# A change to a kernel

A Trainium2 kernel in raw Bass. Each change is traced through the code before it is run; then its result is given, and at the end why.

## The inputs

From the reference program:

~~~python
kernel_name = 'mk_decoder_preln_d2_seqx_r8_9c5384'
~~~

The reference program's inputs, by name, type and shape:

~~~text
x: float32 [16, 56, 256]
ctx_1024: float32 [16, 1500, 128]
L0_attn_Wq: float32 [256, 256]
L0_attn_bq: float32 [256]
L0_attn_Wk: float32 [256, 256]
L0_attn_bk: float32 [256]
L0_attn_Wv: float32 [256, 256]
L0_attn_bv: float32 [256]
L0_attn_Wo: float32 [256, 256]
L0_attn_bo: float32 [256]
L0_attn_alibi_slopes: float32 [16]
L0_xattn_Wq: float32 [256, 2048]
L0_xattn_Wk: float32 [128, 2048]
L0_xattn_Wv: float32 [128, 2048]
L0_xattn_Wo: float32 [2048, 256]
L0_xattn_gq: float32 [128]
L0_xattn_gk: float32 [128]
L0_ffn_factors: float32 [8, 256, 256]
L0_ffn_bias: float32 [256]
L1_attn_W_Q: float32 [256, 256]
L1_attn_W_K: float32 [128, 256]
L1_attn_W_V: float32 [128, 256]
L1_attn_W_O: float32 [256, 256]
L1_xattn_Wq: float32 [256, 256]
L1_xattn_bq: float32 [256]
L1_xattn_Wk: float32 [128, 256]
L1_xattn_bk: float32 [256]
L1_xattn_Wv: float32 [128, 256]
L1_xattn_bv: float32 [256]
L1_xattn_Wkv_dca: float32 [128, 512]
L1_xattn_bkv_dca: float32 [512]
L1_xattn_qn_w: float32 [16]
L1_xattn_qn_b: float32 [16]
L1_xattn_kn_w: float32 [16]
L1_xattn_kn_b: float32 [16]
L1_xattn_kn_dca_w: float32 [16]
L1_xattn_kn_dca_b: float32 [16]
L1_xattn_Wo: float32 [256, 256]
L1_xattn_bo: float32 [256]
L1_ffn_gate_w: float32 [16, 256]
L1_ffn_w1: float32 [16, 64, 256]
L1_ffn_w2: float32 [16, 256, 64]
L1_ffn_w3: float32 [16, 64, 256]
L1_ffn_ws_gate: float32 [256, 256]
L1_ffn_ws_up: float32 [256, 256]
L1_ffn_ws_down: float32 [256, 256]
L1_ffn_shared_gate_w: float32 [1, 256]
~~~

## The kernel

This version passes the check below. Parts that the changes do not touch are left out, as marked.

~~~python
from contextlib import ExitStack
import numpy as np
import concourse.bass as bass
from concourse import mybir
from concourse.alu_op_type import AluOpType as ALU
ACT = mybir.ActivationFunctionType
AX = mybir.AxisListType
F32 = mybir.dt.float32
F32R = mybir.dt.float32r
U32 = mybir.dt.uint32
P = 128
B, S, D = 16, 56, 256
R = 2 * S
NT = B // 2
G = 2
SL = 64
H, HD = 16, 16
HM = 8
KC = D // P
# ... lines 20 to 24 left out
NDCA = 16
XD = 128
E, FI = 16, 64
FA = E * FI + D
EW = FA // FI
CHUNK = 3
CREDIT = 6
ACC = [8, 0, 0] + [8] * (CT - 3)
# ... lines 33 to 43 left out
class Step:
    def __init__(self, sem, n=1):
        self.sem, self.n = sem, n
    def credit(self, eng):
        eng.sem_inc(self.sem, CREDIT * self.n)
    def done(self, index):
        return (index + 1 + CREDIT) * self.n
def wait(eng, step, index):
    eng.wait_ge(step.sem, step.done(index))
# ... lines 53 to 69 left out
def build(nc, a, out):
    ctx = ExitStack()
    with ctx:
# ... lines 73 to 77 left out
        def step(name, n=1):
            s = Step(sem(name), n)
            by_engine[name.split("_")[0]].append(s)
            return s
        PS = ctx.enter_context(nc.psum_tensor("PS", [P, 8, 512], F32))
        x = sb("x", [P, NT, D])
        ident = sb("ident", [P, P])
# ... lines 85 to 91 left out
        eidx = sb("eidx", [P, E])
# ... lines 93 to 106 left out
        lnst = sb("lnst", [P, G, 6])
        lnmv = sb("lnmv", [P, G, 2])
        lnve = sb("lnve", [P, G])
        lnrs = sb("lnrs", [P, G])
        xn = sb("xn", [P, G, D])
        xT = sb("xT", [P, G, KC, R])
# ... lines 113 to 119 left out
        def region(start, size):
            used[start] = 0
            def take(*shape):
                n = int(np.prod(shape))
                at = start + used[start]
# ... lines 125 to 143 left out
        th = take(G, FA)
        hm = take(G, FA)
        hT = take(G, FA // P, R)
        lg = take(G, H + 1)
        le = take(G, H)
        lm = take(G, 1)
        top = take(G, 8)
        topi = sb("topi", [P, G, 8], U32)
        topf = take(G, 8)
        tw = take(G, 4)
        hot = take(G, 2, E)
        comb = take(G, EW)
# ... lines 156 to 158 left out
        w13 = take(KC, 2, FA)
        w2 = take(FA // P, D)
        wr = take(KC, E + 1)
# ... lines 162 to 250 left out
        sp_out = sem("sp_out")
        pool_init = sem("pool_init")
        pe_beat, dve_beat, pool_beat = sem("pe_beat"), sem("dve_beat"), sem("pool_beat")
        dve_setup = sem("dve_setup")
        dve_x = step("dve_x")
        dve_stats, dve_aggr, dve_xn = step("dve_stats"), step("dve_aggr"), step("dve_xn")
        pool_ve, pool_rs = step("pool_ve"), step("pool_rs")
        pe_xT, act_xT = step("pe_xT"), step("act_xT")
        pe_y = step("pe_y")
# ... lines 260 to 293 left out
        act_q1, dve_q1m, dve_kmd = step("act_q1"), step("dve_q1m", 2), step("dve_kmd", 2)
        act_yh, pe_vd, dve_vd = sem("act_yh"), sem("pe_vd"), sem("dve_vd")
        pe_k1, act_k1c, act_k1s, dve_k1ss = step("pe_k1"), step("act_k1c"), step("act_k1s"), step("dve_k1ss")
        pool_k1v, pool_k1r, dve_k1n, pe_k1T, act_k1T = (
            step("pool_k1v"), step("pool_k1r"), step("dve_k1n"), step("pe_k1T"), step("act_k1T"))
        act_v, pe_zs, dve_zr = step("act_v"), step("pe_zs"), step("dve_zr")
        act_scrap = step("act_scrap")
        act_t = step("act_t")
        sp_moe = sem("sp_moe")
# ... lines 303 to 310 stand in the diff
        @block.sync
        def _(sp):
            for s in by_engine["sp"]:
                s.credit(sp)
            sp.dma_start(x[0:R, :, :], a["x"].rearrange("(j r) c -> r j c", r=R)).then_inc(sp_x, 16)
            for dst, name in ((ident, "ident"), (wq0, "wq0"), (wk0, "wk0"), (wv0, "wv0"), (bqk0, "bqk0")):
                sp.dma_start(dst[:], a[name]).then_inc(sp_w0, 16)
            sp.dma_start(bv0, a["bv0"]).then_inc(sp_w0, 16)
            for dst, name in ((hmask, "hmask"), (causal, "causal"), (rel, "rel"), (zsel, "zsel"), (wo0, "wo0"), (cosT, "cosT"), (sinT, "sinT"), (eidx, "eidx")):
                sp.dma_start(dst[:], a[name]).then_inc(sp_w0, 16)
            sp.dma_start(rows[0:P:32, :], a["rows"]).then_inc(sp_w0, 16)
            sp.dma_start(slopes[:, :], a["slopes"].partition_broadcast(P)).then_inc(sp_w0, 16)
            for dst, name in ((wq_x0, "wq_x0"), (wkT_x0, "wkT_x0"), (wvT_x0, "wvT_x0"), (wo_x0, "wo_x0"),
                              (wk_x0, "wk_x0"), (gqk, "gqk"), (lncol, "lncol"), (bvcol, "bvcol")):
                sp.dma_start(dst[:], a[name]).then_inc(sp_wx0, 16)
            def context(X):
                def part(b, c):
                    span = slice(c * CHUNK * CR, (c + 1) * CHUNK * CR)
                    sp.dma_start(cxT[:, span], a["ctxT"][b, :, span]).then_inc(sp_cxT[c].sem, 16)
                def part_rows(b, c):
                    span = slice(c * CHUNK * CR, (c + 1) * CHUNK * CR)
                    sp.dma_start(cxn[0:CR, c * CHUNK:(c + 1) * CHUNK, :],
                                 a["ctx"][b, span, :].rearrange("(t r) c -> r t c", r=CR)).then_inc(sp_cxn[c].sem, 16)
                def parts(b):
                    for c in range(CT // CHUNK):
                        wait(sp, act_chi, (X * B + b - 1) * (CT // CHUNK) + c)
                        wait(sp, dve_clo, (X * B + b - 1) * (CT // CHUNK) + c)
                        part(b, c)
                def parts_rows(b):
                    for c in range(CT // CHUNK):
                        wait(sp, pe_pv, (X * B + b - 1) * CT + CHUNK * c + CHUNK - 1)
# ... lines 342 to 348 left out
                with loop(sp, 1, B - 1) as b:
# ... lines 350 to 354 left out
            wait(sp, pe_qt, 4 * NT - 1)
            context(0)
            wait(sp, dve_ot, B - 1)
            sp.dma_start(factors, a["factors"]).then_inc(sp_fac, 16)
            for dst, name in ((wq_x1, "wq_x1"), (wkv_d, "wkv_d"), (wo_x1, "wo_x1"), (ydT, "ydT"),
                              (wk_x1, "wk_x1"), (wv_x1, "wv_x1")):
                sp.dma_start(dst, a[name]).then_inc(sp_wx1, 16)
            for dst, name in ((bq_x1, "bq_x1"), (bkv_d, "bkv_d"), (bk_x1[:, :], "bk_x1")):
                sp.dma_start(dst, a[name].partition_broadcast(P)).then_inc(sp_wx1, 16)
            for dst, name in ((wq1, "wq1"), (wk1, "wk1"), (wv1, "wv1"), (wo1, "wo1")):
                sp.dma_start(dst, a[name]).then_inc(sp_w1, 16)
            wait(sp, pe_y, NT + 2 * ROWS_AT[3] + 1)
            sp.dma_start(wop_a, a["wop_x1"][:, 0:3]).then_inc(sp_wop, 16)
            sp.wait_ge(act_whi, 4)
            sp.wait_ge(dve_wlo, 2)
            sp.dma_start(wop_x1[3], a["wop_x1"][:, 3]).then_inc(sp_wop, 16)
            wait(sp, dve_x, 5 * NT - 1)
            context(1)
# ... lines 373 to 381 stand in the diff
                s.credit(pe)
            def norm_T(js, L, bank=0):
                for g, j in enumerate(js):
                    wait(pe, dve_xn, L + j)
                    wait(pe, act_xT, L + j - 1)
                    for k in range(KC):
                        ins = pe.transpose(PS[:, bank, k * R:(k + 1) * R], xn[0:R, g, k * P:(k + 1) * P],
                                           ident[0:R, 0:R])
                    ins.then_inc(pe_xT.sem, 1)
            def project(left, right, row, bank, ready=None):
                if row is not None:
                    at = slice(32 * row, 32 * row + 1)
                    pe.matmul(PS[0:R, bank, 0:D], ones[at, 0:R], rows[at, :], start=True, stop=False)
                if ready is not None:
                    wait(pe, *ready)
                for n, (le, ri) in enumerate(zip(left, right)):
                    ins = pe.matmul(PS[0:R, bank, 0:D], le, ri, start=(row is None and n == 0), stop=(n == len(left) - 1))
                ins.then_inc(pe_y.sem, 1)
            def self_scores(js, U, J, ready):
                for g, j in enumerate(js):
# ... lines 402 to 404 left out
                    wait(pe, dve_x, J + j - G)
# ... lines 406 to 451 left out
            def front_0(js):
                norm_T(js, 0)
                for g, j in enumerate(js):
                    wait(pe, act_xT, j)
# ... lines 456 to 468 left out
            def tiles(i, more):
                js = [i * G + g for g in range(G)]
                self_scores(js, 0, 0, [(act_q, 0), (dve_km0, 0)])
                self_values(js, wv0, D)
                if more:
                    front_0([j + G for j in js])
                else:
                    norm_T(range(G), NT)
                self_probabilities_T(js, 0, lambda j: (dve_p, j))
                self_weighted(js, 0)
                context_out(js, 0, SA, wo0, 0)
# ... lines 480 to 644 left out
            def tiles(i, more):
                js = [i * G + g for g in range(G)]
                def between():
                    if more:
                        norm_T([j + G for j in js], NT)
# ... lines 650 to 703 left out
            def front_1(js, first):
                norm_T(js, 2 * NT + 6 if first else 3 * NT)
                L = 2 * NT + 6 if first else 3 * NT
# ... lines 707 to 761 left out
            wait(pe, dve_x, 3 * NT - 1)
            def dca_queries(js):
                norm_T(js, 4 * NT)
                for g, j in enumerate(js):
                    wait(pe, act_xT, 4 * NT + j)
# ... lines 767 to 777 left out
            def tiles(i, more):
                js = [i * G + g for g in range(G)]
                self_scores(js, NT, 3 * NT, [(dve_km1, 0)])
                self_values(js, wv1, P)
                if more:
                    front_1([j + G for j in js], False)
                else:
                    dca_queries(range(G))
                self_probabilities_T(js, NT, lambda j: (act_e, NT + j))
                self_weighted(js, NT)
                context_out(js, NT, SA, wo1, None)
                if not more:
                    dca_queries_T(range(G))
# ... lines 791 to 793 left out
            def tiles(i, more):
                js = [i * G + g for g in range(G)]
                for g, j in enumerate(js):
                    wait(pe, act_q1, j)
                    wait(pe, dve_kmd, j)
                    wait(pe, dve_x, 4 * NT + j - G)
                    for b in range(2):
                        for m in range(KC):
                            at = m * HM * NDCA
                            ins = pe.matmul(PS[SL * b:SL * b + SL, S_BANKS[g][0], at:at + HM * NDCA],
                                            DCA.qT[:, g, m, S * b:S * b + SL], DCA.Km[:, g, b, m], start=True, stop=True,
                                            skip_group_check=True)
# ... lines 806 to 808 left out
                for g, j in enumerate(js):
                    wait(pe, act_e, 2 * NT + j)
                    wait(pe, act_cT, 2 * NT + j - G)
                    for m in range(KC):
                        ins = pe.transpose(PS[:, S_BANKS[g][1], m * P:(m + 1) * P], DCA.Z[:, g, m * P:(m + 1) * P], ident[:, :])
                    ins.then_inc(pe_pTd.sem, 1)
                for g, j in enumerate(js):
                    wait(pe, act_pTd, j)
                    for b in range(2):
                        for m in range(KC):
                            ins = pe.matmul(PS[SL * b:SL * b + SL, S_BANKS[g][0], m * HM * HV:(m + 1) * HM * HV],
                                            DCA.PT[:, g, m, SL * b:SL * b + SL], DCA.va[:, 2 * j + b, m, :],
                                            start=True, stop=True, skip_group_check=True)
# ... lines 822 to 829 left out
            pe.wait_ge(dve_wlo, 3)
            wait(pe, dve_x, 5 * NT - 1)
            pe.wait_ge(pool_init, 19)
            pe.matmul(PS[:, 4, 0:QW], ident[:, :], un, start=True, stop=True)
            cross_attention(1)
            pe.wait_ge(sp_wop, 2 * 16)
            for j in range(NT):
                wait(pe, dve_ot, B + 2 * j + 1)
                wait(pe, dve_x, 5 * NT + j - 2)
# ... lines 839 to 895 stand in the diff
                s.credit(act)
            def norm_T(js, L, to=xT, bank=0):
                for g, j in enumerate(js):
                    wait(act, pe_xT, L + j)
                    act.copy(to[:, g], PS[:, bank, 0:KC * R].rearrange("p (k r) -> p k r", k=KC))\
                       .then_inc(act_xT.sem, 1)
            def self_values(js, U, pairs):
                for g, j in enumerate(js):
                    wait(act, pe_v, U + j)
                    for e in range(2):
                        at = slice(SL * e, SL * e + S)
                        v = PS[at, Q_BANKS[g], 0:2 * pairs * HD].rearrange("p (b a d) -> p b a d", b=2, a=pairs)
                        ins = act.copy(SA.va[at, g, :, 0:pairs, e * HV:e * HV + HD], v)
                    ins.then_inc(act_va.sem, 1)
            def self_exponentials(js, U, scale):
                for g, j in enumerate(js):
                    z = SA.Z[:, g, :, 0:S]
                    wait(act, dve_z, U + j)
                    if U == 0:
                        act.activation(z, z, ACT.Tanh, scale=1.0 / (30.0 * HD ** 0.5)).then_inc(act_tanh.sem, 1)
                        wait(act, act_tanh, j)
                    act.activation(z, z, ACT.Exp, scale=30.0 if U == 0 else scale).then_inc(act_e.sem, 1)
            def self_probabilities_T(js, U):
                for g, j in enumerate(js):
                    for n in range(2):
                        act.wait_ge(pe_pT.sem, pe_pT.done(U + j) - 1 + n)
                        act.copy(SA.PT[:, g, 4 * n:4 * n + 4, :], PS[:, S_BANKS[g][n], :].rearrange("p (h q) -> p h q", h=4))\
                           .then_inc(act_pT.sem, 1)
            def context_out(js, U, V, bias):
                for g, j in enumerate(js):
# ... lines 926 to 931 left out
                    else:
                        act.copy(to, c).then_inc(act_cT.sem, 1)
# ... lines 934 to 940 left out
            def tiles(i, more):
                js = [i * G + g for g in range(G)]
                after = [j + G for j in js]
                self_values(js, 0, PAIRS)
                if more:
                    norm_T(after, 0)
                else:
                    norm_T(range(G), NT)
                self_exponentials(js, 0, None)
                if more:
                    queries_0(after)
                self_probabilities_T(js, 0)
                context_out(js, 0, SA, bv0)
# ... lines 954 to 963 left out
            def squares(b, t, half):
                K = b * CT + t
                for n in (0, 1) if half == 0 else (2, 3):
# ... lines 967 to 971 left out
                    else:
                        wait(act, pool_vek, K - 2)
                        done = b * sum(ACC) + sum(ACC[:t]) + 4 * (n // 2)
# ... lines 975 to 1101 left out
            def tiles(i, more):
                js = [i * G + g for g in range(G)]
                def between():
                    if more:
                        norm_T([j + G for j in js], NT)
                for u in range(4 * G + 2):
                    if u < 4 * G:
                        n, k4 = u % 4, 4 * js[0] + u
                        wait(act, pe_qx, k4)
                        wait(act, dve_ssa, k4 - 4)
                        act.activation(sq_a[0:R, n * 512:(n + 1) * 512], PS[0:R, 1 + n, :], ACT.Square)\
                           .then_inc(act_sqa.sem, 1)
                    if u == 4 * G:
                        between()
                    if u >= 2:
                        n, k4 = (u - 2) % 4, 4 * js[0] + u - 2
                        wait(act, pe_qhT, k4)
                        wait(act, pe_qt, k4 - 4)
                        act.copy(qhT[:, 4 * n:4 * n + 4, :], PS[:, 5 + n % 2, 0:4 * R].rearrange("p (h r) -> p h r", h=4))\
                           .then_inc(act_qhT.sem, 1)
# ... lines 1122 to 1132 left out
            act.copy(y_heads.rearrange("p b (h t) -> p b h t", h=HM),
                     ydT.rearrange("p (b t) -> p b t", b=B).unsqueeze(2).broadcast_to([P, B, HM, NDCA])).then_inc(act_yh, 1)
# ... lines 1135 to 1139 left out
            act.copy(w_hi[:, 0:D], wk_x1).then_inc(act_whi, 1)
            act.wait_ge(dve_setup, 22)
            act.copy(b_hi, bk_x1[0:1, :]).then_inc(act_whi, 1)
            act.copy(ones_r, ones[0:1, :]).then_inc(act_whi, 1)
# ... lines 1144 to 1147 left out
            for n in range(2):
                act.wait_ge(pe_kdT, n + 1)
                act.activation(kTd[:, :, n * P:(n + 1) * P], PS[:, 1, 0:KC * P].rearrange("p (m r) -> p m r", m=KC),
                               ACT.Identity, scale=lncol[:, 4:5], bias=lncol[:, 5:6]).then_inc(act_kd, 1)
# ... lines 1152 to 1158 left out
            def dca_queries_T(js):
                for g, j in enumerate(js):
                    wait(act, pe_q1T, j)
                    wait(act, dve_q1m, j - G)
                    act.activation(DCA.qT[:, g, :, 0:R], PS[:, Q_BANKS[g], 0:KC * R].rearrange("p (m r) -> p m r", m=KC),
                                   ACT.Identity, scale=lncol[:, 0:1], bias=lncol[:, 1:2]).then_inc(act_q1.sem, 1)
            def tiles(i, more):
                js = [i * G + g for g in range(G)]
                self_values(js, NT, PAIRS // 2)
                if more:
                    norm_T([j + G for j in js], 3 * NT)
                else:
                    norm_T(range(G), 4 * NT)
                self_exponentials(js, NT, D ** -0.5)
                if not more:
                    dca_query_squares(range(G))
                self_probabilities_T(js, NT)
                context_out(js, NT, SA, None)
                if not more:
                    dca_queries_T(range(G))
            with loop(act, 0, NT // G - 1) as i:
                tiles(i, True)
            tiles(NT // G - 1, False)
            def tiles(i, more):
                js = [i * G + g for g in range(G)]
                after = [j + G for j in js]
                if more:
                    norm_T(after, 4 * NT)
                for g, j in enumerate(js):
                    wait(act, dve_z, 2 * NT + j)
                    act.activation(DCA.Z[:, g, :], DCA.Z[:, g, :], ACT.Exp, scale=HD ** -0.5).then_inc(act_e.sem, 1)
                for g, j in enumerate(js):
                    wait(act, pe_pTd, j)
                    act.copy(DCA.PT[:, g], PS[:, S_BANKS[g][1], 0:KC * P].rearrange("p (m q) -> p m q", m=KC))\
                       .then_inc(act_pTd.sem, 1)
                if more:
                    dca_query_squares(after)
                context_out(js, 2 * NT, DCA, bvcol)
                if more:
                    dca_queries_T(after)
            with loop(act, 0, NT // G - 1) as i:
                tiles(i, True)
# ... lines 1201 to 1230 stand in the diff
                s.credit(dve)
            def norm(js, L, J):
                for g, j in enumerate(js):
                    if J > 0:
                        wait(dve, dve_x, J - NT + j)
                    dve.bn_stats(lnst[0:R, g, :], x[0:R, j, :]).then_inc(dve_stats.sem, 1)
                for g, j in enumerate(js):
                    wait(dve, dve_stats, L + j)
                    dve.sem_inc(dve_beat, 1)
                    dve.bn_aggr(lnmv[0:R, g, :], lnst[0:R, g, :]).then_inc(dve_aggr.sem, 1)
                for g, j in enumerate(js):
                    wait(dve, pool_rs, L + j)
                    wait(dve, pe_xT, L + j - G)
                    dve.tensor_scalar(xn[0:R, g, :], x[0:R, j, :], lnmv[0:R, g, 0:1], lnrs[0:R, g:g + 1],
                                      ALU.subtract, ALU.mult).then_inc(dve_xn.sem, 1)
            def head_sel(T):
                return hmask[:, :].unsqueeze(2).broadcast_to([P, HM, T])
            def less_largest(js, U, V, banks, largest, z):
                for g, j in enumerate(js):
                    s = banks(g).rearrange("p m (h t) -> p m h t", h=HM)
                    wait(dve, pe_s, U + j)
                    top_of = largest[:, g, :].rearrange("p (m h) -> p m h", m=KC)
                    dve.tensor_reduce(top_of, s, AX.X, ALU.max).then_inc(dve_mx.sem, 1)
                    wait(dve, dve_mx, U - NT + j)
                    dve.tensor_tensor(z(g), s, top_of.unsqueeze(3).broadcast_to([P, KC, HM, V.T]), ALU.subtract)\
                       .then_inc(dve_z.sem, 1)
            def normal_context(js, U, V):
                for g, j in enumerate(js):
                    wait(dve, pe_o, U + j)
                    o = PS[:, S_BANKS[g][0], 0:H * HV].rearrange("p (h d) -> p h d", h=H)
                    dve.reciprocal(V.rc[:, g, :], o[:, :, HD]).then_inc(dve_rc.sem, 1)
                    wait(dve, dve_rc, U + j)
                    if U == NT:
                        dve.tensor_tensor(V.cx[:, g, :].rearrange("p (h m d) -> p m h d", h=HM, m=KC),
                                          o[:, :, 0:HD].rearrange("p (m h) d -> p m h d", m=KC),
                                          V.rc[:, g, :].rearrange("p (m h) -> p m h", m=KC).unsqueeze(3)
                                          .broadcast_to([P, KC, HM, HD]), ALU.mult).then_inc(dve_cx.sem, 1)
# ... lines 1268 to 1273 left out
            def add_rows(js, J, banks=(2, 2)):
                for g, j in enumerate(js):
                    wait(dve, pe_y, J + j)
                    dve.tensor_tensor(x[0:R, j, :], x[0:R, j, :], PS[0:R, banks[g], 0:D], ALU.add).then_inc(dve_x.sem, 1)
# ... lines 1278 to 1281 left out
            dve.tensor_tensor(abias[:, :, :], rel[:, :].unsqueeze(1).broadcast_to([P, H, S]),
                              slopes[:, :].unsqueeze(2).broadcast_to([P, H, S]), ALU.mult).then_inc(dve_setup, 1)
# ... lines 1284 to 1293 left out
            def tiles(i, more):
                js = [i * G + g for g in range(G)]
                after = [j + G for j in js]
                if more:
                    norm(after, 0, 0)
                else:
                    norm(range(G), NT, NT)
                for g, j in enumerate(js):
                    wait(dve, pe_s, j)
                    dve.tensor_tensor(SA.Z[:, g, :, 0:S].rearrange("p (m h) t -> p m h t", m=KC),
                                      self_banks(g).rearrange("p m (h t) -> p m h t", h=HM),
                                      abias[:, :, :].rearrange("p (m h) t -> p m h t", m=KC), ALU.add).then_inc(dve_z.sem, 1)
                for g, j in enumerate(js):
                    wait(dve, act_e, j)
                    z = SA.Z[:, g, :, 0:S]
                    dve.tensor_tensor(z, z, causal[:, :].unsqueeze(1).broadcast_to([P, H, S]), ALU.mult)\
                       .then_inc(dve_p.sem, 1)
                if more:
                    masked_keys_0(after)
                normal_context(js, 0, SA)
                add_rows(js, 0, banks=(3, 6))
# ... lines 1315 to 1485 left out
            def tiles(i, more):
                js = [i * G + g for g in range(G)]
                def between():
                    if more:
                        norm([j + G for j in js], NT, NT)
# ... lines 1491 to 1585 left out
            def rotate(js):
                for g, j in enumerate(js):
# ... lines 1588 to 1596 left out
                    dve.tensor_tensor(SA.qT[:, g, :, 0:R], rope[:, 0], rope[:, 1], ALU.add).then_inc(dve_qk1.sem, 1)
                    dve.tensor_tensor(rope[:, 2, 0], rope[:, 2, 0], rope[:, 2, 1], ALU.add).then_inc(dve_qk1.sem, 1)
                    wait(dve, dve_qk1, j)
                    for b in range(2):
                        dve.tensor_tensor(SA.Km[:, g, b, 0].rearrange("p (h t) -> p h t", h=HM),
                                          rope[:, 2, 0, b * S:(b + 1) * S].unsqueeze(1).broadcast_to([P, HM, S]),
                                          head_sel(S), ALU.mult).then_inc(dve_km1.sem, 1)
# ... lines 1604 to 1606 left out
            def dca_query_sums(js):
                for g, j in enumerate(js):
                    wait(dve, pe_q1, j)
                    dve.tensor_tensor(qs[0:R, g, :], PS[0:R, Q_BANKS[g], 0:D], bq_x1[0:R, :], ALU.add).then_inc(dve_qs.sem, 1)
# ... lines 1611 to 1614 left out
            def dca_normal_queries(js):
                for g, j in enumerate(js):
                    wait(dve, pool_q1r, j)
                    q = qs[0:R, g, :].rearrange("p (h d) -> p h d", h=H)
                    dve.tensor_tensor(q, q, spread(rs1a[0:R, g, :], R, HD), ALU.mult).then_inc(dve_q1n.sem, 1)
# ... lines 1620 to 1627 left out
            def tiles(i, more):
                js = [i * G + g for g in range(G)]
                after = [j + G for j in js]
                if more:
                    wait(dve, dve_x, 3 * NT - 1)
                    norm(after, 3 * NT, 0)
                else:
                    norm(range(G), 4 * NT, 4 * NT)
                less_largest(js, NT, SA, self_banks, SA.mx, lambda g: SA.Z[:, g, :, 0:S].rearrange("p (m h) t -> p m h t", m=KC))
                if more:
                    rotate(after)
                else:
                    dca_query_sums(range(G))
                normal_context(js, NT, SA)
                if not more:
                    dca_normal_queries(range(G))
                    dve.wait_ge(act_kd, 4)
                    dca_masked_keys(range(G))
                add_rows(js, 3 * NT, banks=(3, 6))
# ... lines 1647 to 1649 left out
            def tiles(i, more):
                js = [i * G + g for g in range(G)]
                after = [j + G for j in js]
                if more:
                    norm(after, 4 * NT, 4 * NT)
# ... lines 1655 to 1659 left out
                for g, j in enumerate(js):
                    wait(dve, act_q1, j)
                    for m in range(KC):
                        dve.tensor_tensor(Qall[:, bass.ds(2 * j, 2), m].rearrange("p b (h s) -> p b h s", h=HM),
                                          DCA.qT[:, g, m, 0:R].rearrange("p (b s) -> p b s", b=2).unsqueeze(2)
                                          .broadcast_to([P, 2, HM, S]),
                                          hmask[:, :].unsqueeze(1).unsqueeze(3).broadcast_to([P, 2, HM, S]), ALU.mult)\
                           .then_inc(dve_q1m.sem, 1)
                if more:
                    dca_normal_queries(after)
                    dca_masked_keys(after)
                add_rows(js, 4 * NT, banks=(3, 6))
            with loop(dve, 0, NT // G - 1) as i:
                tiles(i, True)
            tiles(NT // G - 1, False)
            dve.wait_ge(pool_init, 14)
# ... lines 1676 to 1742 stand in the diff
                s.credit(pool)
            pool.memset(nhalf[:, :], -0.5).then_inc(pool_init, 1)
            pool.memset(ones[:, :], 1.0).then_inc(pool_init, 1)
            def clear_self(count):
                pool.memset(SA.qT, 0.0).then_inc(pool_init, 1)
                pool.memset(SA.va, 0.0).then_inc(pool_init, 1)
                pool.memset(SA.Z[:, :, :, S:SL], 0.0).then_inc(pool_init, 1)
                pool.wait_ge(pool_init, count)
                pool.memset(SA.va[0:SL, :, :, :, HD:HV], 1.0).then_inc(pool_init, 1)
                pool.wait_ge(pool_init, count + 1)
# ... lines 1753 to 1755 left out
            def norm(js, L, eps):
                for g, j in enumerate(js):
                    wait(pool, dve_aggr, L + j)
                    pool.sem_inc(pool_beat, 1)
                    pool.tensor_scalar(lnve[0:R, g:g + 1], lnmv[0:R, g, 1:2], eps, None, ALU.add).then_inc(pool_ve.sem, 1)
                    wait(pool, pool_ve, L + j)
                    pool.tensor_tensor(lnrs[0:R, g:g + 1], lnve[0:R, g:g + 1], nhalf[0:R, 0:1], ALU.pow)\
                        .then_inc(pool_rs.sem, 1)
            with loop(pool, 0, NT // G) as i:
                norm([i * G + g for g in range(G)], 0, 1e-5)
            norm(range(G), NT, 1e-5)
            def key_norms(b, t):
# ... lines 1768 to 1771 left out
                pool.sem_inc(pool_beat, 1)
# ... lines 1773 to 1777 left out
            def less_maximum(X, b, t):
# ... lines 1779 to 1788 left out
                pool.tensor_tensor(s, s, Mb[0:n_rows, DIFF[X]:], ALU.subtract).then_inc(pool_d.sem, 1)
            def key_norms_1(b, t):
# ... lines 1791 to 1793 left out
                pool.sem_inc(pool_beat, 1)
# ... lines 1795 to 1809 left out
            def stage_outputs(j):
# ... lines 1811 to 1813 left out
                else:
                    wait(pool, pe_y, NT + 2 * ROWS_AT[j // G - 1] + g)
                pool.sem_inc(pool_beat, 1)
# ... lines 1817 to 1881 left out
def layout(v):
# ... lines 1883 to 1920 left out
    out.update(
# ... lines 1922 to 1925 left out
        w13=np.stack([chunks(np.concatenate([f[e].reshape(E * FI, D), f[w]]).T)
                      for e, w in (("L1_ffn_w1", "L1_ffn_ws_gate"), ("L1_ffn_w3", "L1_ffn_ws_up"))], axis=2),
        w2=chunks(np.concatenate([f["L1_ffn_w2"].transpose(0, 2, 1).reshape(E * FI, D), f["L1_ffn_ws_down"].T])),
        wr=chunks(np.concatenate([f["L1_ffn_gate_w"], f["L1_ffn_shared_gate_w"]]).T),
# ... lines 1930 to 1939 left out
    out.update(
        ident=np.eye(P, dtype=np.float32),
# ... lines 1942 to 1945 left out
        eidx=np.broadcast_to(np.arange(E, dtype=np.float32), (P, E)),
# ... lines 1947 to 1961 left out
~~~

## The check

Each version is built for the chip and then run in the instruction-level simulator with its race detector on. The run must end, and the outputs must be finite and agree with the reference within bounds. A version can fail by a data race, a semaphore race, a deadlock, NaN or inf, wrong values, a read of memory that it has not written, or a refusal by the build. The simulator fills memory that was never written with NaN and refuses most reads of bytes that still belong to an earlier tile. The race detector takes semaphore waits and drains, with what follows from them, as order. Queue order serves between TensorE's matmuls and transposes, except in the row-tile case below; on another engine it does not order a compute instruction's write after an earlier compute instruction's read, whatever the distance. It also counts as data races, when nothing orders them, two engines on one PSUM bank and 32-partition quadrant, reads included; two matmuls from different row tiles of one tiling mode into one bank and quadrant; and two Pool instructions in which different Q7 cores both read or both write the same 16 partitions, the cores being counted from each operand's start partition. A wait on an engine's compute instruction covers its earlier compute instructions. Most reads of SBUF or PSUM bytes last written under another tensor's name are refused, padding included.

## Change 1, to the kernel above

~~~diff
--- before.py
+++ after.py
@@ -303,8 +303,8 @@
         pe_lg, dve_lg, dve_lm, dve_le, act_le = step("pe_lg"), step("dve_lg"), step("dve_lm"), step("dve_le"), step("act_le", 2)
         dve_top, dve_topi, dve_topf, dve_tw, dve_hot, dve_comb = (
             step("dve_top"), step("dve_topi"), step("dve_topf"), step("dve_tw", 3), step("dve_hot", 2), step("dve_comb", 2))
-        pe_h, act_th, dve_h, pe_hT, act_hT, dve_hT = (
-            step("pe_h"), step("act_th"), step("dve_h", 3), step("pe_hT"), step("act_hT"), step("dve_hT"))
+        pe_h, act_th, dve_h, pe_hT, act_hT = (
+            step("pe_h", 2), step("act_th"), step("dve_h", 3), step("pe_hT", 3), step("act_hT", 3))
         def loop(eng, start, end):
             return nc.Fori(start, end, 1, engines=bass.OrderedEngineSet([eng.engine]), hint_back_edge=True)
         block = ctx.enter_context(nc.Block())
@@ -373,9 +373,10 @@
             wait(sp, dve_ot, 2 * B - 1)
             for dst, name in ((w13, "w13"), (w2, "w2"), (wr, "wr")):
                 sp.dma_start(dst, a[name]).then_inc(sp_moe, 16)
-            wait(sp, dve_x, 7 * NT - 1)
-            sp.dma_start(out.rearrange("(j r) c -> r j c", r=R), x[0:R, :, :]).then_inc(sp_out, 16)
-            sp.wait_ge(sp_out, 16)
+            for j in range(1, NT, G):
+                wait(sp, dve_x, 6 * NT + j)
+                sp.dma_start(out.rearrange("(j r) c -> r j c", r=R)[:, j - 1:j + 1], x[0:R, j - 1:j + 1, :]).then_inc(sp_out, 16)
+            sp.wait_ge(sp_out, 16 * NT // G)
         @block.tensor
         def _(pe):
             for s in by_engine["pe"]:
@@ -839,57 +840,55 @@
                 project([Qall[:, 2 * j, 0, r * R:(r + 1) * R] for r in range(4)], wop_x1, None, 2 + j % 2)
             pe.wait_ge(sp_moe, 3 * 16)
             wait(pe, dve_x, 6 * NT - 1)
-            def tiles(i, more):
-                js = [i * G + g for g in range(G)]
-                def between():
-                    if more:
-                        norm_T([j + G for j in js], 5 * NT)
-                for g, j in enumerate(js):
-                    wait(pe, act_xT, 5 * NT + j)
-                    wait(pe, dve_lg, j - 1)
-                    wait(pe, dve_hT, i * G - 1)
-                    for k in range(KC):
-                        ins = pe.matmul(PS[0:R, 7, 0:E + 1], xT[:, g, k], wr[:, k, :], start=(k == 0), stop=(k == KC - 1))
-                    ins.then_inc(pe_lg.sem, 1)
-                for g, j in enumerate(js):
-                    wait(pe, dve_x, 6 * NT + i * G - 1)
-                    for w, c, n in ((0, 0, 512), (0, 512, 512), (0, 1024, 256), (1, 0, 256), (1, 256, 512), (1, 768, 512)):
-                        if (w, c) == (0, 0):
-                            pe.wait_ge(dve_h.sem, dve_h.done(j - 1) - 2)
-                        elif (w, c) == (0, 1024):
-                            pe.wait_ge(dve_h.sem, dve_h.done(j - 1) - 1)
-                        at = w * FA + c
+            def expert_norm_T(j):
+                wait(pe, dve_xn, 5 * NT + j)
+                wait(pe, act_xT, 5 * NT + j - 1)
+                wait(pe, dve_x, 6 * NT + j - 3)
+                for k in range(KC):
+                    ins = pe.transpose(PS[:, 0, k * R:(k + 1) * R], xn[0:R, j % G, k * P:(k + 1) * P], ident[0:R, 0:R])
+                ins.then_inc(pe_xT.sem, 1)
+            def router(j):
+                wait(pe, act_xT, 5 * NT + j)
+                wait(pe, act_hT, j - 2)
+                for k in range(KC):
+                    ins = pe.matmul(PS[0:R, 7, 0:E + 1], xT[:, j % G, k], wr[:, k, :], start=(k == 0), stop=(k == KC - 1))
+                ins.then_inc(pe_lg.sem, 1)
+            def hidden(j):
+                for w in range(2):
+                    if j:
+                        pe.wait_ge(dve_h.sem, dve_h.done(j - 1) - 2 + w)
+                    for c, n in ((0, 512), (512, 512), (1024, 256)):
                         for k in range(KC):
-                            ins = pe.matmul(PS[0:R, 1 + at // 512, at % 512:at % 512 + n], xT[:, g, k],
-                                            w13[:, k, w, c:c + n], start=(k == 0), stop=(k == KC - 1),
-                                            skip_group_check=True)
+                            ins = pe.matmul(PS[0:R, 1 + 3 * w + c // 512, 0:n], xT[:, j % G, k],
+                                            w13[:, k, w, c:c + n], start=(k == 0), stop=(k == KC - 1))
                     ins.then_inc(pe_h.sem, 1)
-                for g, j in enumerate(js):
-                    wait(pe, dve_h, j)
-                    for n in range(3):
-                        if n == 0:
-                            wait(pe, act_hT, j * 2 - 1)
-                            wait(pe, act_xT, 5 * NT + i * G + G - 1)
-                        elif n == 1:
-                            wait(pe, dve_hT, j - 1)
-                            wait(pe, dve_lg, i * G + G - 1)
-                        else:
-                            wait(pe, act_hT, j * 2)
-                        for c in range(4 * n, min(4 * n + 4, FA // P)):
-                            ins = pe.transpose(PS[:, 7 if n == 1 else 0, (c % 4) * R:(c % 4 + 1) * R],
-                                               hm[0:R, g, c * P:(c + 1) * P], ident[0:R, 0:R])
-                        ins.then_inc(pe_hT.sem, 1)
-                    if g == G - 1:
-                        wait(pe, act_hT, j * 2 + 1)
-                        between()
-                    wait(pe, act_hT, j * 2 + 1)
-                    wait(pe, dve_hT, j)
-                    wait(pe, dve_x, 6 * NT + j - 1)
-                    project([hT[:, g, c] for c in range(FA // P)], [w2[:, c, :] for c in range(FA // P)], None, 6)
-            norm_T(range(G), 5 * NT)
-            with loop(pe, 0, NT // G - 1) as i:
-                tiles(i, True)
-            tiles(NT // G - 1, False)
+            def hidden_T(j):
+                wait(pe, dve_h, j)
+                for n in range(3):
+                    if n == 0:
+                        wait(pe, act_xT, 5 * NT + min(j + 2, NT - 1))
+                    elif n == 1:
+                        wait(pe, dve_lg, min(j + 1, NT - 1))
+                    else:
+                        pe.wait_ge(act_hT.sem, act_hT.done(j) - 2)
+                    for c in range(4 * n, min(4 * n + 4, FA // P)):
+                        ins = pe.transpose(PS[:, 7 if n == 1 else 0, (c % 4) * R:(c % 4 + 1) * R],
+                                           hm[0:R, j % G, c * P:(c + 1) * P], ident[0:R, 0:R])
+                    ins.then_inc(pe_hT.sem, 1)
+            def experts_out(j):
+                wait(pe, act_hT, j)
+                project([hT[:, j % G, c] for c in range(FA // P)], [w2[:, c, :] for c in range(FA // P)], None, 0)
+            expert_norm_T(0)
+            for j in range(NT):
+                router(j)
+                hidden(j)
+                if j + 1 < NT:
+                    expert_norm_T(j + 1)
+                if j:
+                    hidden_T(j - 1)
+                    experts_out(j - 1)
+            hidden_T(NT - 1)
+            experts_out(NT - 1)
         @block.scalar
         def _(act):
             for s in by_engine["act"]:
@@ -1201,30 +1200,29 @@
             tiles(NT // G - 1, False)
             wait(act, dve_x, 5 * NT - 1)
             cross_attention(1)
-            def tiles(i, more):
-                js = [i * G + g for g in range(G)]
-                def between():
-                    if more:
-                        norm_T([j + G for j in js], 5 * NT)
-                for g, j in enumerate(js):
-                    wait(act, dve_le, j)
-                    act.activation(le[0:R, g, :], le[0:R, g, :], ACT.Exp).then_inc(act_le.sem, 1)
-                    act.activation(lg[0:R, g, E:E + 1], lg[0:R, g, E:E + 1], ACT.Tanh, scale=0.5).then_inc(act_le.sem, 1)
-                for g, j in enumerate(js):
-                    wait(act, pe_h, j)
-                    act.activation(th[0:R, g, :], PS[0:R, 1:4, :].rearrange("p a n -> p (a n)")[:, 0:FA], ACT.Tanh,
-                                   scale=0.5).then_inc(act_th.sem, 1)
-                for g, j in enumerate(js):
-                    for n in (0, 2):
-                        wait(act, pe_hT, j * 3 + n)
-                        c = min(4, FA // P - 4 * n)
-                        act.copy(hT[:, g, 4 * n:4 * n + c, :], PS[:, 0, 0:c * R].rearrange("p (c r) -> p c r", c=c))\
-                           .then_inc(act_hT.sem, 1)
-                between()
-            norm_T(range(G), 5 * NT)
-            with loop(act, 0, NT // G - 1) as i:
-                tiles(i, True)
-            tiles(NT // G - 1, False)
+            def expert_norm_T(j):
+                wait(act, pe_xT, 5 * NT + j)
+                act.copy(xT[:, j % G], PS[:, 0, 0:KC * R].rearrange("p (k r) -> p k r", k=KC)).then_inc(act_xT.sem, 1)
+            def hidden_T(j):
+                for n in range(3):
+                    act.wait_ge(pe_hT.sem, pe_hT.done(j) - 2 + n)
+                    c = min(4, FA // P - 4 * n)
+                    act.copy(hT[:, j % G, 4 * n:4 * n + c, :],
+                             PS[:, 7 if n == 1 else 0, 0:c * R].rearrange("p (c r) -> p c r", c=c)).then_inc(act_hT.sem, 1)
+            expert_norm_T(0)
+            for j in range(NT):
+                g = j % G
+                wait(act, dve_le, j)
+                act.activation(le[0:R, g, :], le[0:R, g, :], ACT.Exp).then_inc(act_le.sem, 1)
+                act.activation(lg[0:R, g, E:E + 1], lg[0:R, g, E:E + 1], ACT.Tanh, scale=0.5).then_inc(act_le.sem, 1)
+                act.wait_ge(pe_h.sem, pe_h.done(j) - 1)
+                act.activation(th[0:R, g, :], PS[0:R, 1:4, :].rearrange("p a n -> p (a n)")[:, 0:FA], ACT.Tanh,
+                               scale=0.5).then_inc(act_th.sem, 1)
+                if j + 1 < NT:
+                    expert_norm_T(j + 1)
+                if j:
+                    hidden_T(j - 1)
+            hidden_T(NT - 1)
         @block.vector
         def _(dve):
             for s in by_engine["dve"]:
@@ -1676,67 +1674,75 @@
             cross_attention(1)
             with loop(dve, 0, NT // G) as i:
                 add_rows([i * G + g for g in range(G)], 5 * NT, banks=(2, 3))
-            def tiles(i, more):
-                js = [i * G + g for g in range(G)]
-                def between():
-                    if more:
-                        norm([j + G for j in js], 5 * NT, 6 * NT)
-                for g, j in enumerate(js):
-                    wait(dve, pe_lg, j)
-                    dve.tensor_copy(lg[0:R, g, :], PS[0:R, 7, 0:E + 1]).then_inc(dve_lg.sem, 1)
-                for g, j in enumerate(js):
-                    wait(dve, dve_lg, j)
-                    dve.tensor_reduce(lm[0:R, g, :], lg[0:R, g, 0:E], AX.X, ALU.max).then_inc(dve_lm.sem, 1)
-                for g, j in enumerate(js):
-                    wait(dve, dve_lm, j)
-                    dve.tensor_scalar(le[0:R, g, :], lg[0:R, g, 0:E], lm[0:R, g, :], None, ALU.subtract)\
-                       .then_inc(dve_le.sem, 1)
-                for g, j in enumerate(js):
-                    wait(dve, act_le, j)
-                    dve.sem_inc(dve_beat, 1)
-                    dve.max(top[0:R, g, :], le[0:R, g, :]).then_inc(dve_top.sem, 1)
-                    wait(dve, dve_top, j)
-                    dve.sem_inc(dve_beat, 1)
-                    dve.max_index(topi[0:R, g, :], top[0:R, g, :], le[0:R, g, :]).then_inc(dve_topi.sem, 1)
-                    wait(dve, dve_topi, j)
-                    dve.tensor_copy(topf[0:R, g, :], topi[0:R, g, :]).then_inc(dve_topf.sem, 1)
-                    dve.tensor_tensor(tw[0:R, g, 0:1], top[0:R, g, 0:1], top[0:R, g, 1:2], ALU.add).then_inc(dve_tw.sem, 1)
-                    dve.wait_ge(dve_tw.sem, dve_tw.done(j) - 2)
-                    dve.reciprocal(tw[0:R, g, 1:2], tw[0:R, g, 0:1]).then_inc(dve_tw.sem, 1)
-                    dve.wait_ge(dve_tw.sem, dve_tw.done(j) - 1)
-                    dve.tensor_scalar(tw[0:R, g, 2:4], top[0:R, g, 0:2], tw[0:R, g, 1:2], 0.5, ALU.mult, ALU.mult)\
-                       .then_inc(dve_tw.sem, 1)
-                    wait(dve, dve_tw, j)
-                    wait(dve, dve_topf, j)
-                    for n in range(2):
-                        dve.tensor_scalar(hot[0:R, g, n, :], eidx[0:R, :], topf[0:R, g, n:n + 1], tw[0:R, g, 2 + n:3 + n],
-                                          ALU.is_equal, ALU.mult).then_inc(dve_hot.sem, 1)
-                    wait(dve, dve_hot, j)
-                    dve.tensor_tensor(comb[0:R, g, 0:E], hot[0:R, g, 0, :], hot[0:R, g, 1, :], ALU.add).then_inc(dve_comb.sem, 1)
-                    dve.tensor_scalar(comb[0:R, g, E:EW], lg[0:R, g, E:E + 1].broadcast_to([R, EW - E]), 1.0, 0.25,
-                                      ALU.add, ALU.mult).then_inc(dve_comb.sem, 1)
-                for g, j in enumerate(js):
-                    wait(dve, act_th, j)
-                    wait(dve, pe_h, j)
-                    flat_h = hm[0:R, g, :]
-                    h1, h3 = (PS[0:R, 1:6, :].rearrange("p a n -> p (a n)")[:, c:c + FA] for c in (0, FA))
-                    dve.scalar_tensor_tensor(flat_h, th[0:R, g, :], 1.0, h1, ALU.add, ALU.mult).then_inc(dve_h.sem, 1)
-                    dve.wait_ge(dve_h.sem, dve_h.done(j) - 2)
-                    dve.tensor_tensor(flat_h, flat_h, h3, ALU.mult).then_inc(dve_h.sem, 1)
-                    dve.wait_ge(dve_h.sem, dve_h.done(j) - 1)
-                    wait(dve, dve_comb, j)
-                    blocks = flat_h.rearrange("p (e i) -> p e i", i=FI)
-                    dve.tensor_tensor(blocks, blocks, comb[0:R, g, :].unsqueeze(2).broadcast_to([R, EW, FI]), ALU.mult)\
-                       .then_inc(dve_h.sem, 1)
-                    if g == G - 1:
-                        between()
-                    wait(dve, pe_hT, j * 3 + 1)
-                    dve.tensor_copy(hT[:, g, 4:8, :], PS[:, 7, 0:4 * R].rearrange("p (c r) -> p c r", c=4)).then_inc(dve_hT.sem, 1)
-                add_rows(js, 6 * NT, banks=(6, 6))
-            norm(range(G), 5 * NT, 6 * NT)
-            with loop(dve, 0, NT // G - 1) as i:
-                tiles(i, True)
-            tiles(NT // G - 1, False)
+            def expert_norm(j):
+                g = j % G
+                wait(dve, dve_x, 5 * NT + j)
+                dve.bn_stats(lnst[0:R, g, :], x[0:R, j, :]).then_inc(dve_stats.sem, 1)
+                wait(dve, dve_stats, 5 * NT + j)
+                dve.bn_aggr(lnmv[0:R, g, :], lnst[0:R, g, :]).then_inc(dve_aggr.sem, 1)
+                wait(dve, pool_rs, 5 * NT + j)
+                wait(dve, pe_xT, 5 * NT + j - G)
+                dve.tensor_scalar(xn[0:R, g, :], x[0:R, j, :], lnmv[0:R, g, 0:1], lnrs[0:R, g:g + 1],
+                                  ALU.subtract, ALU.mult).then_inc(dve_xn.sem, 1)
+            def router(j):
+                g = j % G
+                wait(dve, pe_lg, j)
+                dve.tensor_copy(lg[0:R, g, :], PS[0:R, 7, 0:E + 1]).then_inc(dve_lg.sem, 1)
+                wait(dve, dve_lg, j)
+                dve.tensor_reduce(lm[0:R, g, :], lg[0:R, g, 0:E], AX.X, ALU.max).then_inc(dve_lm.sem, 1)
+                wait(dve, dve_lm, j)
+                dve.tensor_scalar(le[0:R, g, :], lg[0:R, g, 0:E], lm[0:R, g, :], None, ALU.subtract)\
+                   .then_inc(dve_le.sem, 1)
+            def combine(j):
+                g = j % G
+                wait(dve, act_le, j)
+                dve.max(top[0:R, g, :], le[0:R, g, :]).then_inc(dve_top.sem, 1)
+                wait(dve, dve_top, j)
+                dve.max_index(topi[0:R, g, :], top[0:R, g, :], le[0:R, g, :]).then_inc(dve_topi.sem, 1)
+                wait(dve, dve_topi, j)
+                dve.tensor_copy(topf[0:R, g, :], topi[0:R, g, :]).then_inc(dve_topf.sem, 1)
+                dve.tensor_tensor(tw[0:R, g, 0:1], top[0:R, g, 0:1], top[0:R, g, 1:2], ALU.add).then_inc(dve_tw.sem, 1)
+                dve.wait_ge(dve_tw.sem, dve_tw.done(j) - 2)
+                dve.reciprocal(tw[0:R, g, 1:2], tw[0:R, g, 0:1]).then_inc(dve_tw.sem, 1)
+                dve.wait_ge(dve_tw.sem, dve_tw.done(j) - 1)
+                dve.tensor_scalar(tw[0:R, g, 2:4], top[0:R, g, 0:2], tw[0:R, g, 1:2], 0.5, ALU.mult, ALU.mult)\
+                   .then_inc(dve_tw.sem, 1)
+                wait(dve, dve_tw, j)
+                wait(dve, dve_topf, j)
+                for n in range(2):
+                    dve.tensor_scalar(hot[0:R, g, n, :], eidx[0:R, :], topf[0:R, g, n:n + 1], tw[0:R, g, 2 + n:3 + n],
+                                      ALU.is_equal, ALU.mult).then_inc(dve_hot.sem, 1)
+                wait(dve, dve_hot, j)
+                dve.tensor_tensor(comb[0:R, g, 0:E], hot[0:R, g, 0, :], hot[0:R, g, 1, :], ALU.add).then_inc(dve_comb.sem, 1)
+                dve.tensor_scalar(comb[0:R, g, E:EW], lg[0:R, g, E:E + 1].broadcast_to([R, EW - E]), 1.0, 0.25,
+                                  ALU.add, ALU.mult).then_inc(dve_comb.sem, 1)
+            def hidden(j):
+                g = j % G
+                wait(dve, act_th, j)
+                flat_h = hm[0:R, g, :]
+                h1, h3 = (PS[0:R, c:c + 3, :].rearrange("p a n -> p (a n)")[:, 0:FA] for c in (1, 4))
+                dve.scalar_tensor_tensor(flat_h, th[0:R, g, :], 1.0, h1, ALU.add, ALU.mult).then_inc(dve_h.sem, 1)
+                dve.wait_ge(dve_h.sem, dve_h.done(j) - 2)
+                wait(dve, pe_h, j)
+                dve.tensor_tensor(flat_h, flat_h, h3, ALU.mult).then_inc(dve_h.sem, 1)
+                dve.wait_ge(dve_h.sem, dve_h.done(j) - 1)
+                wait(dve, dve_comb, j)
+                blocks = flat_h.rearrange("p (e i) -> p e i", i=FI)
+                dve.tensor_tensor(blocks, blocks, comb[0:R, g, :].unsqueeze(2).broadcast_to([R, EW, FI]), ALU.mult)\
+                   .then_inc(dve_h.sem, 1)
+            def expert_added(j):
+                wait(dve, pe_y, 6 * NT + j)
+                dve.tensor_tensor(x[0:R, j, :], x[0:R, j, :], PS[0:R, 0, 0:D], ALU.add).then_inc(dve_x.sem, 1)
+            expert_norm(0)
+            for j in range(NT):
+                router(j)
+                if j + 1 < NT:
+                    expert_norm(j + 1)
+                combine(j)
+                hidden(j)
+                if j:
+                    expert_added(j - 1)
+            expert_added(NT - 1)
         @block.gpsimd
         def _(pool):
             for s in by_engine["pool"]:
~~~

### Trace

1. Hunks in order.
   - Steps: `pe_h` becomes 2 per tile, `pe_hT` 3, `act_hT` 3. `dve_hT` is gone.
   - SP: the output leaves as four DMAs of two tiles each, on `sp_out`.
   - PE: the pair loop becomes a straight loop over NT=8 tiles. Bank 0 carries norm transposes, hidden transposes n=0,2 and the expert output. Banks 1-3 and 4-6 hold the two hidden halves, and bank 7 the router and transposes n=1.
   - ACT: copies to `xT` and to all three parts of `hT`, plus exp and tanh.
   - DVE: `expert_norm`, `router`, `combine`, `hidden`, `expert_added`. The `hT` copy and the `dve_beat` increments are gone here.

2. Counts.
   - `done(j)` is (j+7)·n. For `pe_h`, `ins.then_inc(pe_h.sem, 1)` stands in the `w` loop, giving two per tile. ACT waits `done(j) - 1`, the first half, and DVE waits for both before `h3`.
   - `pe_hT` is incremented once per n, and ACT waits `done(j) - 2 + n`, which matches.
   - `act_hT` gets three per tile. PE's `done(j) - 2` is the first copy.
   - For router(0), `act_hT` at -2 needs 15 and the credit is 18, so it passes.

3. SP. j=1,3,5,7 wait for `dve_x` 6NT+j and send tiles j-1 and j. Four increments of 16 make 64, and `16 * NT // G` is 64. Only the full total is awaited, so sharing one semaphore is sound. Each source tile is final by its wait.

4. Shapes. FA=1280 splits into 512+512+256, so half w fills banks 1+3w to 3+3w. `PS[0:R, c:c + 3, :]` flattened and cut to FA matches for c=1 and 4. Every matmul stays in one bank. Each DVE op has one PSUM tensor input: `h1` with `th`, then `h3` with `hm`. No operand breaks a PSUM rule.

5. Do hidden banks 1-6 get overwritten early? For j=0, router(0) has waited for `act_xT` 5NT, an ACT copy after ACT's `cross_attention(1)`, and PE has waited for `dve_x` 6NT-1. For later j, half 0 waits for `dve_h` `done(j-1) - 2`, the op that reads `h1` after `act_th`. Half 1 waits for `done(j-1) - 1`, the `h3` read. Both are closed.

6. Bank 7. In trip 1, does router(1) overwrite bank 7 before DVE's copy of tile 0? Router(1) waits for `act_xT` 5NT+1, which follows `dve_xn` 5NT+1, issued on DVE after the wait for `dve_lg` 0. In trip 4, hidden_T(2) in trip 3 has waited for `dve_lg` 3, and `wait(pe, act_hT, j - 2)` covers ACT's n=1 read. hidden_T(j-1) waits for `dve_lg` min(j,7), so router(j)'s result has been read. This bank is ordered throughout.

7. SBUF reuse, two slots.
   - `xT` slot: the copy waits for `pe_xT` j, issued after hidden(j-2).
   - `hm`: DVE's first write waits for `act_th` j, behind `pe_h` j, which follows hidden_T(j-2) on PE.
   - `hT`: ACT's write follows `pe_hT` j, after experts_out(j-2).
   - `lnmv`: does bn_aggr(j) overtake the xn read of j-2 on the same engine? router(j-1) has waited for `pe_lg` j-1, which implies `dve_xn` j-1.
   - `comb`: its read in hidden(j-2) is covered by `expert_added(j-2)`'s wait for `pe_y`, which runs in trip j-1.
   - `lnrs`: Pool's write waits for `dve_aggr` j, behind DVE's earlier reads. Pool's printed `norm` takes tiles in order; its last call is left out.

8. Bank 0, middle trip j=4 on PE: expert_norm_T(5), hidden_T(3), experts_out(3). The bank's previous content is experts_out(2), which DVE reads in `expert_added(2)`, `dve_x` 6NT+2. expert_norm_T(5) carries `wait(pe, dve_x, 6 * NT + j - 3)`, which is 6NT+2. hidden_T(3) n=0 then waits for `act_xT` 5NT+5, the ACT read. n=2 waits for the first `hT` copy. The output matmul waits for all of `act_hT`. All are ordered here, but the DVE read is covered only by the wait inside `expert_norm_T`.

9. Last trip, j=7. `if j + 1 < NT` is false, so expert_norm_T does not run, and its `dve_x` wait goes with it. PE runs router(7), hidden(7), hidden_T(6). What is in bank 0? experts_out(5) from trip 6, read by `expert_added(5)`, `dve_x` 6NT+5. The latest `dve_x` wait on PE was expert_norm_T(7) in trip 6: 6NT+4.
   - hidden_T(6) n=0 waits for `dve_h` 6 and `act_xT` 5NT+7.
   - On DVE, trip 6 runs router(6), expert_norm(7), combine(6), hidden(6), expert_added(5). `dve_h` 6 comes from hidden(6), just before `expert_added(5)`.
   - `act_xT` 5NT+7 stems from `dve_xn` 7, earlier still.
   - hidden(7) waits only for `dve_h` of tile 6. router(7) waits for `act_xT` 7 and `act_hT` 5, and ACT waits for nothing from `expert_added`.
   - `dve_lg` 7 does follow the add on DVE, but it is awaited at n=1, after n=0 has written bank 0.

   So the transpose into bank 0 is unordered against DVE's read of `PS[0:R, 0, 0:D]`.

10. The tail repeats this more plainly. After experts_out(6), `hidden_T(NT - 1)` waits for `dve_h` 7, `act_xT` 5NT+7 and, before n=1, `dve_lg` 7. DVE's `expert_added(6)` comes after hidden(7) in queue order, so none of these covers it. PE transposes n=0 into bank 0 while DVE may still read or not have started reading tile 6's output. Only the order of two queues stands between them. The Trainium skill's PSUM page says engines need a semaphore per bank and quadrant and that a PE write against a VectorE read there is a collision. Partitions 0-111 are common to both.

11. Deadlock? PE in trip j needs `dve_h` j-1 and `dve_lg` j. DVE's hidden(j) needs `act_th` j, which needs `pe_h` j, issued before hidden_T(j-1). `expert_added(j-1)` needs `pe_y`, which needs ACT's three copies, each following PE's transposes. No cycle appears. Clamping with `min(j + 2, NT - 1)` never asks for an unissued copy.

12. Removed `dve_beat` increments: no printed line waits on that semaphore. The lines left out could, so this stays open, with small weight.

13. Weighing: the run should reach the last trips with good order, and there bank 0 has a PE write with no wait on the DVE read of the expert output, at hidden_T(6) and again at hidden_T(7). The missing order holds on every schedule, so a race detector should report it. Wrong values for the last tiles are only possible, depending on timing. The forecast is a data race on PSUM bank 0.

Verdict before the run: it fails with a data race (chance of passing: 5 in 100).

### Result

The version failed with a data race.

~~~text
PsumBankConflict: PSUM bank conflict (core 0): PE WRITE(PS) and the earlier DVE READ(PS) both use PSUM bank 0, partitions 0-31, and nothing orders them: the earlier instruction is DVE instruction #3048 and engine PE is only synchronized with DVE instructions through #3047.
Prior Instruction I-13189 : DVE TensorTensor wait:S[pe_y]>=60 out=[dt.float32@x_set+1280:[[2048, 112], [1, 256]]] in=[dt.float32@x_set+1280:[[2048, 112], [1, 256]], dt.float32@PS_set:[[4096, 112], [1, 256]]] op=AluOpType.add  update:S[dve_x]++1
Current Instruction I-5359 :  PE Matmult wait:S[act_xT]>=54 out=[dt.float32@PS_set:[[4096, 128], [1, 112]]] in=[dt.float32@ident_set:[[128, 112], [1, 112]], dt.float32@big_set+2560:[[33244, 112], [1, 128]]] start_tensor_calc=True stop_tensor_calc=True is_transpose=True tile_size=(128, 128) tile_position=(0, 0) 
~~~

## Trying a fix

Step 9 found it. The PE transpose waiting for `act_xT` 54 is index 47, `hidden_T(6)` n=0; the DVE add waiting for `pe_y` 60 is index 53, `expert_added(5)`. `hidden_T` must itself wait for `dve_x` of tile j-1, which also mends step 10's tail.

~~~diff
--- before.py
+++ after.py
@@ -868,4 +868,5 @@
                     if n == 0:
                         wait(pe, act_xT, 5 * NT + min(j + 2, NT - 1))
+                        wait(pe, dve_x, 6 * NT + j - 1)
                     elif n == 1:
                         wait(pe, dve_lg, min(j + 1, NT - 1))
~~~

For trips 1 to 6 the new wait repeats the count that `expert_norm_T` already awaited. For `hidden_T(6)` and `hidden_T(7)` it asks for the adds of tiles 5 and 6. Those need `pe_y` 5 and 6 and hidden halves already issued on PE, so no cycle arises. No count changes. The remaining risk is a fault in the last few instructions that the stop concealed, which seems small. Chance of passing: 91 in 100.

The patched version passed the check.

The run confirms that the wait in `hidden_T` orders the bank 0 transposes of the last two calls behind the adds. The patch cures the fault and keeps the change; it gives up the unsafe overlap of those transposes with the adds. The cause says `hidden_T` "must itself wait": the same wait on PE just before the last two calls would also do. The patched version was not run on a chip.

## Why change 1 failed

The deciding rule, in the Trainium skill's PSUM page and the message alike, is that a PE write and a DVE read of one bank and quadrant need an order. By that page an overlap on a chip raises `PSUM_COLLISION` and can corrupt the read; a late read would take the transpose's data.

Before the change the expert output had bank 6 to itself, and `wait(pe, dve_x, 6 * NT + j - 1)` stood before `project`.

The trace in hindsight. Step 9 decided it: it named the reported pair. One clause is false: step 8 says that in a middle trip the DVE read is covered only by the `dve_x` wait inside `expert_norm_T`. In trip 4 the `dve_xn` 5NT+5 wait in `expert_norm_T(5)` covers it too, since DVE issues that op after `expert_added(2)`, and so does the `act_xT` 5NT+5 wait in `hidden_T(3)`. In trip 7 there is no norm of a next tile, and `min(j + 2, NT - 1)` holds the `act_xT` wait at 5NT+7, so these covers are missing as well. Step 10's second place, `hidden_T(7)` against `expert_added(6)`, is real by the code but was not reported, since the run stopped at the first. The patched version does not have it. Step 7 left Pool's last `norm` call and step 12 left waits on `dve_beat` to unseen lines; the patched version keeps both as they were, so neither fails this check.

To carry over. When a shared PSUM bank's reader is awaited only through the next tile's work, which the last trip of a pipelined loop skips, trace the last trip and the code after the loop for the next write to that bank.
